# A change to a kernel

A Trainium2 kernel in raw Bass. Each change is traced through the code before it is run; then its result is given, and at the end why.

## The inputs

From the reference program:

~~~python
kernel_name = 'mk_adaln_d2_jaxref_r8_e98f23'
~~~

The reference program's inputs, by name, type and shape:

~~~text
L0_attn_x: float32 [8, 256, 128]
L0_attn_w_q: float32 [128, 1024]
L0_attn_w_kv: float32 [128, 1024]
L0_attn_w_proj: float32 [64, 1]
L0_attn_ln_local_g: float32 [64]
L0_attn_ln_local_b: float32 [64]
L0_attn_ln_global_g: float32 [64]
L0_attn_ln_global_b: float32 [64]
L0_attn_w_out: float32 [1024, 128]
L0_attn_b_out: float32 [128]
L0_ffn_gate_w: float32 [4, 128, 2730]
L0_ffn_gate_b: float32 [4, 2730]
L0_ffn_up_w: float32 [4, 128, 2730]
L0_ffn_up_b: float32 [4, 2730]
L0_ffn_down_w: float32 [4, 2730, 128]
L0_ffn_down_b: float32 [4, 128]
L0_ffn_router_w: float32 [128, 4]
L0_c: float32 [8, 128]
L0_wmod: float32 [128, 768]
L1_attn_Wq: float32 [128, 128]
L1_attn_bq: float32 [128]
L1_attn_Wk: float32 [128, 128]
L1_attn_bk: float32 [128]
L1_attn_Wv: float32 [128, 128]
L1_attn_bv: float32 [128]
L1_attn_Wo: float32 [128, 128]
L1_attn_bo: float32 [128]
L1_attn_rel_bias: float32 [32, 16]
L1_attn_W1: float32 [128, 128]
L1_attn_b1: float32 [128]
L1_attn_W2: float32 [128, 128]
L1_attn_b2: float32 [128]
L1_ffn_Wg: float32 [128, 16]
L1_ffn_w1: float32 [16, 128, 512]
L1_ffn_w2: float32 [16, 512, 128]
L1_c: float32 [8, 128]
L1_wmod: float32 [128, 768]
~~~

## The kernel

This version passes the check below. Parts that the changes do not touch are left out, as marked.

~~~python
from contextlib import ExitStack
import concourse.bass as bass
from concourse import mybir
import numpy as np
F32 = mybir.dt.float32
F32R = mybir.dt.float32r
BF16 = mybir.dt.bfloat16
U32 = mybir.dt.uint32
I32 = mybir.dt.int32
ALU = mybir.AluOpType
ACT = mybir.ActivationFunctionType
X = mybir.AxisListType.X
P = 128
NB, NT, D = 8, 256, 128
TILES = NT // P
TOK = NB * NT
H0, DH0 = 16, 64
HP = H0 // 2
INNER = H0 * DH0
# ... lines 20 to 41 left out
for _name, _width in (("ident", P), ("ones", P), ("before", P), ("mask", MCOLS), ("cosk", TILES * DH0),
                      ("sink", TILES * DH0), ("rotq", 2 * NT), ("segs", TILES * 32), ("iota", SEG),
# ... lines 44 to 47 left out
def constants():
# ... lines 49 to 61 left out
    freq = (1.0 / np.float32(10000.0) ** (np.arange(0, DH0, 2, dtype=np.float32) / np.float32(DH0))).astype(np.float32)
    angle = (np.arange(NT, dtype=np.float32)[:, None] * freq[None, :]).astype(np.float32)
    angle = np.concatenate([angle, angle], 1)
    sign = np.where(np.arange(DH0) < DH0 // 2, -1.0, 1.0)
    cos, sin = np.cos(angle.astype(np.float64)), np.sin(angle.astype(np.float64)) * sign
    put("cosk", cos.reshape(TILES, P, DH0).transpose(1, 0, 2))
    put("sink", sin.reshape(TILES, P, DH0).transpose(1, 0, 2))
    scale = float(DH0) ** -0.5
    both = np.stack([np.tile(cos.T, (2, 1)), np.tile(sin.T, (2, 1))], 1) * scale
# ... lines 71 to 80 left out
class Bank:
# ... lines 82 to 84 left out
    def index(self, name, slot):
        early = [x for x, kind in self.order if kind == "E"]
        late = [x for x, kind in self.order if kind == "L"]
        every = [x for x, _ in self.order]
        ne, nl = len(early), len(late)
        if isinstance(slot, int) and slot <= 0:
            return (slot + 1) * ne + early.index(name)
# ... lines 92 to 120 left out
def known_zero(n):
    return isinstance(n, int) and n <= 0
def layer0_attention(nc, io, keep):
    with ExitStack() as ctx:
        def sb(name, shape, dt=F32):
            return ctx.enter_context(nc.sbuf_tensor(name, shape, dt))
        def sem(name):
            return ctx.enter_context(nc.semaphore(name))
# ... lines 129 to 135 left out
        half = sb("half", [P, TILES * H0])
        wq = sb("wq", [P, 2, INNER])
        wkv = sb("wkv", [P, INNER])
        wout = sb("wout", [P, HP, D])
        wproj = sb("wproj", [P, DH0])
        lng = sb("lng", [P, 4, DH0])
# ... lines 142 to 159 left out
        kvc = sb("kvc", [P, TILES, INNER])
        V = sb("V", [P, 2, TILES, INNER])
        wmod = V[:].rearrange("p a t c -> p (a t c)")[:, 0:12 * D].rearrange("p (l n) -> p l n", l=2)
        modr = kvc[0:NB].rearrange("p t c -> p (t c)")[:, 0:12 * D].rearrange("p (l n) -> p l n", l=2)
        mean = sb("mean", [P, TILES, H0])
        ssq = sb("ssq", [P, TILES, H0])
        krs = sb("krs", [P, TILES, H0])
        lg = sb("lg", [P, TILES, H0])
        seg = sb("seg", [H0, 4, NT])
        segm = sb("segm", [H0, 3, NSEG])
        pk = sb("pk", [P, TILES, H0])
        wk = sb("wk", [P, TILES, INNER])
        gc = sb("gc", [P, 4, DH0])
        gsq = sb("gsq", [P, 4, DH0])
        gst = sb("gst", [P, 3, 4])
        gk = sb("gk", [P, 4, DH0])
        gv = sb("gv", [32, 2, HP, P])
        kT = sb("kT", [P, 2, HP, KW])
# ... lines 178 to 184 left out
        attT = sb("attT", [P, HP, NT])
# ... lines 186 to 190 left out
        h2 = sb("h2", [P, TILES, D])
        h2T = sb("h2T", [P, NT])
        rl = sb("rl", [P, TILES, 8])
        top = sb("top", [P, TILES, 8])
        topi = sb("topi", [P, TILES, 8], U32)
        topf = sb("topf", [P, TILES, 2])
        hot = sb("hot", [P, 2, TILES, E0])
        both = sb("both", [P, TILES, E0])
        seen = sb("seen", [P, TILES + 1, E0])
        pos = sb("pos", [P, TILES, E0])
        hp_ = sb("hotpos", [P, 2, TILES, E0])
        slotf = sb("slotf", [P, 2, TILES])
        ew = sb("ew", [P, 3, TILES])
        tilesf = sb("tilesf", [P, 2 * E0 + 1])
        tilesi = sb("tilesi", [P, E0], I32)
        slot_now = sb("slot_now", [P, 2, TILES], U32)
        slots, mixw = keep["slots"], keep["mixw"]
        S = ctx.enter_context(nc.psum_tensor("S", [P, 2, 512], F32))
        PT = ctx.enter_context(nc.psum_tensor("PT", [P, 2, 512], F32))
        Q = ctx.enter_context(nc.psum_tensor("Q", [P, 512], F32))
        O = ctx.enter_context(nc.psum_tensor("O", [P, 512], F32))
        A0 = ctx.enter_context(nc.psum_tensor("A0", [P, 512], F32))
        A1 = ctx.enter_context(nc.psum_tensor("A1", [P, 512], F32))
        const_in = sem("const_in"); w_in = sem("w_in"); small_in = sem("small_in")
        cast = sem("cast"); half_set = sem("half_set"); gv_zero = sem("gv_zero");
        pt_zero = sem("pt_zero"); seen_zero = sem("seen_zero"); rl_set = sem("rl_set"); zero_set = sem("zero_set")
        silu_c = sem("silu_c"); mod_mm = sem("mod_mm"); mod_step = sem("mod_step"); mod_out = sem("mod_out")
        rel_in = sem("rel_in"); rel_mm = sem("rel_mm"); rel_out = sem("rel_out"); rel_d = sem("rel_d")
        filled = sem("filled"); taken = sem("taken")
        x_in = sem("x_in"); modb_in = (sem("modb_in0"), sem("modb_in1")); wq_in = sem("wq_in")
        ln_step = sem("ln_step")
# ... lines 222 to 228 stand in the diff
        gv_in = sem("gv_in")
        q_mm = sem("q_mm"); q_rot = sem("q_rot"); q_sum = sem("q_sum")
        s_mm = sem("s_mm"); s_max = sem("s_max"); s_exp = sem("s_exp")
        pT_mm = sem("pT_mm"); pT_out = sem("pT_out")
        z_recip = sem("z_recip"); p_norm = sem("p_norm"); o_mm = sem("o_mm"); aT_out = sem("aT_out")
        r_step = sem("r_step"); ln2_rstd = sem("ln2_rstd"); h2_done = sem("h2_done")
        t_step = sem("t_step"); t_exp = sem("t_exp"); slot_out = sem("slot_out"); kv_rstd = sem("kv_rstd"); g_rstd = sem("g_rstd")
        scat = sem("scat"); count_mm = sem("count_mm"); count_out = sem("count_out")
        bank0 = Bank(sem("a0_full"), sem("a0_drained"), "kv00:E kv10:E out:L lgT:E h2T:L G:E kT2:E gkT:E pos:L")
        bank1 = Bank(sem("a1_full"), sem("a1_drained"), "hT:E kv01:E kv11:E pkT:E router:L kT0:E kT1:E kT3:E")
        where = {}
        for b, t in ((bank0, A0), (bank1, A1)):
            for name, _ in b.order:
                where[name] = (b, t)
        n_w, n_wq, n_small = 5, 4, 2
        block = ctx.enter_context(nc.Block())
        @block.sync
        def _(sp):
            sp.dma_start(cT[:], io["cT"]).then_inc(small_in, 16)
            sp.dma_start(wmod, io["wmod"].rearrange("l p n -> p l n")).then_inc(small_in, 16)
            sp.dma_start(relb[:], io["rel_bias"]).then_inc(rel_in, 16)
            sp.dma_start(bucket[:], io["bucket"]).then_inc(rel_in, 16)
            sp.dma_start(const[:], io["const"]).then_inc(const_in, 16)
            sp.dma_start(xt[:], io["x"].rearrange("(n p) d -> p n d", p=P)).then_inc(x_in, 16)
            sp.wait_ge(mod_step, 7)
            sp.dma_start(mod_d.rearrange("l b n -> b l n"), modr).then_inc(mod_out, 16)
            sp.dma_start(wkv[:], io["w_kv"]).then_inc(w_in, 16)
            sp.dma_start(wproj[:], io["w_proj"].partition_broadcast(P)).then_inc(w_in, 16)
            sp.dma_start(lng[:], io["ln"].partition_broadcast(P)).then_inc(w_in, 16)
            sp.dma_start(bout[:], io["b_out"].partition_broadcast(P)).then_inc(w_in, 16)
            sp.dma_start(rw[:], io["router_w"]).then_inc(w_in, 16)
# ... lines 260 to 262 left out
            w_halves = io["w_q"].rearrange("p (h s d) -> p h s d", s=2, d=DH0 // 2)
            q_halves = wq[:, 1].rearrange("p (h s d) -> p h s d", s=2, d=DH0 // 2)
# ... lines 265 to 272 left out
            for e in range(E0):
                sp.dma_start(io["list0"][e * TOK:(e + 1) * TOK].rearrange("(p a r) d -> p a (r d)", p=P, r=2), zero[:, None, :].broadcast_to([P, TOK // P // 2, 256])).then_inc(filled, 16)
            sp.dma_start(io["list1"][0:TOK].rearrange("(p a r) d -> p a (r d)", p=P, r=2), zero[:, None, :].broadcast_to([P, TOK // P // 2, 256])).then_inc(filled, 16)
            sp.wait_ge(gv_zero, 1)
            def pooled_values(b, bp):
                sp.wait_ge(g_norm, 3 * (b + 1))
                if not known_zero(b - 1):
                    sp.wait_ge(o_mm, HP * (b - 1))
                take_waits(sp, taken)
                for g in range(4):
                    for e in range(2):
                        sp.dma_start(gv[16 * e:16 * e + 16, bp, 2 * g:2 * g + 2, e * DH0:(e + 1) * DH0],
# ... lines 285 to 294 left out
        def _(pe):
# ... lines 296 to 319 left out
                if t == 0 and n == 0:
                    bank1.wait_emptied(pe, "hT", slot)
                bank, a = use(f"kv{t}{n}", slot)
                pe.matmul(a[:], hT[:, bp, t * P:(t + 1) * P], wkv[:, n * 512:(n + 1) * 512],
                          start=True, stop=True).then_inc(bank.full, 1)
            def lgT_mm(slot, b):
                pe.wait_ge(lg_red, 2 * (b + 1))
                bank, a = use("lgT", slot)
                for k in range(TILES):
                    mm = pe.transpose(a[0:H0, k * P:(k + 1) * P], lg[:, k, :], ident)
                mm.then_inc(bank.full, 1)
            def pkT_mm(slot, b):
                pe.wait_ge(seg_step, SEG_STEPS * (b + 1))
                bank, a = use("pkT", slot)
                take_waits(pe, taken)
                for k in range(TILES):
                    mm = pe.transpose(a[:, k * H0:(k + 1) * H0], seg[:, 2, k * P:(k + 1) * P], ident[0:H0, 0:H0])
                mm.then_inc(bank.full, 1)
            def G_mm(slot, b):
                pe.wait_ge(wk_done, 2 * (b + 1))
                bank, a = use("G", slot)
                for g in range(4):
                    for k in range(TILES):
                        mm = pe.matmul(a[32 * g:32 * g + 32, 0:256], cst("segs")[:, 32 * k:32 * k + 32],
                                       wk[:, k, 256 * g:256 * g + 256], start=(k == 0), stop=(k == TILES - 1))
                mm.then_inc(bank.full, 1)
            def gkT_mm(slot, b):
                pe.wait_ge(g_norm, 3 * (b + 1))
                bank, a = use("gkT", slot)
                for u in range(2):
                    mm = pe.transpose(a[:, u * P:(u + 1) * P], gk[:, 2 * u:2 * u + 2, :], ident)
# ... lines 351 to 357 stand in the diff
                        mm = pe.transpose(a[:, u * NT + k * P:u * NT + (k + 1) * P],
                                          V[:, bp, k, (2 * c + u) * P:(2 * c + u + 1) * P], ident)
                mm.then_inc(bank.full, 1)
            def q_proj(n, bp, hp):
                if not known_zero(n):
                    pe.wait_ge(q_rot, n)
                for s in range(2):
                    mm = pe.matmul(Q[:, s * NT:(s + 1) * NT], wq[:, s, hp * P:(hp + 1) * P], hT[:, bp, :],
                                   start=True, stop=True)
                mm.then_inc(q_mm, 1)
            def scores(n, b, bp, hp):
                if hp == 0:
                    bank1.wait_emptied(pe, "kT3", b - 1)
                    bank0.wait_emptied(pe, "gkT", b - 1)
                pe.wait_ge(q_sum, n + 1)
                if not known_zero(n):
                    pe.wait_ge(s_exp, 4 * n)
                for e, at in ((0, 0), (1, SCOLS - P)):
                    pe.matmul(S[:, e, M_AT[e]:SCOLS], identb[:], maskb[:, at:at + SCOLS - M_AT[e]], start=True, stop=False,
                              skip_group_check=True)
                for t, e, to, lo, w in ((1, 0, 0, NSEG, KEYS[1]), (1, 1, 0, 0, KEYS[1]), (0, 0, 0, NSEG, P), (0, 1, 0, 0, KEYS[0]),
                                        (0, 0, P, 0, NSEG)):
                    head = slice(e * DH0, (e + 1) * DH0)
                    mm = pe.matmul(S[:, e, S_AT[t] + to:S_AT[t] + to + w], qr[head, hp % 2, t * P:(t + 1) * P],
                                   kT[head, bp, hp, lo:lo + w], start=False, stop=(t == 0), skip_group_check=True)
                mm.then_inc(s_mm, 1)
            def pT_tr(n, hp):
                pb = hp % 2
                pe.wait_ge(p_norm, n + 1)
                if not known_zero(n):
                    pe.wait_ge(pT_out, n)
# ... lines 389 to 395 left out
            def av(n, b, bp, hp):
# ... lines 397 to 403 left out
                for kt, first, keys in ((0, 0, 0), (1, P, 2 * P)):
                    for e in range(2):
                        head = (2 * hp + e) * DH0
                        mm = pe.matmul(O[e * DH0:(e + 1) * DH0, first:NT], V[:, bp, kt, head:head + DH0],
                                       pT[:, pb, e, keys:keys + NT - first], start=False, stop=(kt == 1), skip_group_check=True)
                mm.then_inc(o_mm, 1)
            def out_mm(slot, b):
                pe.wait_ge(aT_out, 8 * (b + 1))
                bank, a = use("out", slot)
                for t in range(TILES):
                    for hp in range(HP):
                        mm = pe.matmul(a[:, t * P:(t + 1) * P], attT[:, hp, t * P:(t + 1) * P], wout[:, hp, :],
                                       start=(hp == 0), stop=(hp == HP - 1))
# ... lines 417 to 436 left out
            def slot_program(slot, bp):
                heads, early, late, _ = parts(slot)
                np_ = 1 - bp
                for hp in range(HP):
                    n = slot * HP + hp
                    if hp == 0 and early:
# ... lines 443 to 446 left out
                    if isinstance(slot, int) and slot == -1 and hp == HP - 1:
# ... lines 448 to 450 left out
                    if hp < HP - 1 and heads:
                        q_proj(n + 1, bp, hp + 1)
                    if hp == HP - 1 and early:
                        q_proj(n + 1, np_, 0)
# ... lines 455 to 458 left out
                    if early and hp == 7:
                        for c in (2, 3):
                            kT_mm(slot, slot + 1, np_, c)
                    if (late if hp < 2 else heads):
                        av(n - 2, slot if hp > 1 else slot - 1, bp if hp > 1 else np_, (hp - 2) % HP)
                    if last:
                        pT_tr(n - 1, (hp - 1) % HP)
                    if early and hp in (0, 1):
                        for k in range(2):
                            kv_mm(slot, slot + 1, np_, hp, k)
                    if early and hp == 4:
# ... lines 470 to 472 left out
                    if early and hp == 5:
                        pkT_mm(slot, slot + 1)
                    if early and hp == 6:
                        kT_mm(slot, slot + 1, np_, 0)
                        G_mm(slot, slot + 1)
                        kT_mm(slot, slot + 1, np_, 1)
                    if early and hp == 7:
                        gkT_mm(slot, slot + 1)
                    if late and hp == 7:
                        pos_mm(slot, slot - 1)
            over_slots(pe, slot_program)
            pe.wait_ge(t_step, T_STEPS * NB)
            pe.wait_ge(q_rot, NB * HP)
            pe.matmul(Q[:, 0:E0], cst("ones"), seen[:, TILES, :], start=True, stop=True).then_inc(count_mm, 1)
        @block.scalar
        def _(act):
            act.wait_ge(small_in, 16 * n_small)
            act.activation(sT[:], cT[:], ACT.Silu).then_inc(silu_c, 1)
            act.wait_ge(rel_mm, 1)
            act.copy(relt[:], Q[0:H1, :]).then_inc(rel_out, 1)
            def exponentials(n, hp):
                act.wait_ge(s_max, n + 1)
                for t in (1, 0):
                    for e in range(2):
                        act.activation(prob[:, hp % 2, prob_at(t, e):prob_at(t, e) + KEYS[t]],
                                       S[:, e, S_AT[t]:S_AT[t] + KEYS[t]], ACT.Exp,
                                       bias=negmax[:, hp % 2, t, e:e + 1],
                                       accum_out=Z[:, hp % 2, t, e:e + 1]).then_inc(s_exp, 1)
            def normalise(n, pb):
                act.wait_ge(z_recip, n + 1)
                for t in (1, 0):
                    for e in range(2):
# ... lines 505 to 510 stand in the diff
                b, l = slot + 1, slot - 1
                for hp in range(HP):
                    n = slot * HP + hp
                    if early and hp == 0:
                        bank1.wait_full(act, "hT", slot)
                        if not known_zero(b - 1):
                            act.wait_ge(q_mm, HP * (b - 1))
                        act.copy(hT[:, np_, :], A1[:, 0:NT]).then_inc(bank1.drained, 1)
                    last = heads if hp > 0 else late
                    if last:
                        normalise(n - 1, (hp - 1) % 2)
                    if heads:
                        if not (isinstance(n, int) and n < 2):
                            act.wait_ge(pT_mm, n - 1)
                        exponentials(n, hp)
                    if (late if hp < 2 else heads):
                        m = n - 2
                        act.wait_ge(o_mm, m + 1)
                        if late and hp == 2:
                            bank0.wait_full(act, "out", slot)
                        act.copy(attT[:, (hp - 2) % HP, :], O[:, 0:NT]).then_inc(aT_out, 1)
                    if last:
                        m, pb = n - 1, (hp - 1) % 2
                        act.wait_ge(pT_mm, m + 1)
                        if not (isinstance(m, int) and m < 2):
                            act.wait_ge(o_mm, m - 1)
                        act.copy(pT[:, pb, 0, :], PT[:, 0, :])
                        act.copy(pT[:, pb, 1, :], PT[:, 1, :]).then_inc(pT_out, 1)
                    if early and hp in (0, 1):
                        t = hp
                        for k, (bank, a) in enumerate(((bank0, A0), (bank1, A1))):
                            bank.wait_full(act, f"kv{t}{k}", slot)
                            if k == 0 and not known_zero(b):
                                act.wait_ge(kv_r, 2 * b + t - 1)
                            act.copy(kvraw[:, t, k * 512:(k + 1) * 512], a[:]).then_inc(bank.drained, 1)
                    if early and hp in (2, 3):
# ... lines 547 to 552 stand in the diff
                    if late and hp == 4:
                        bank0.wait_full(act, "h2T", slot)
                        if not known_zero(l):
                            bank1_router_read = T_STEPS * (l - 1) + 1
                            act.wait_ge(t_step, bank1_router_read)
                        act.copy(h2T[:], A0[:, 0:NT]).then_inc(bank0.drained, 1)
                    if early and hp == 6:
                        bank0.wait_emptied(act, "G", slot)
                        act.activation(gsq[:], gc[:], ACT.Square).then_inc(g_sq, 1)
                    if late and hp == 7:
                        act.wait_ge(t_step, T_STEPS * l + 4)
                        act.activation(ew[:, 1, :], ew[:, 0, :], ACT.Exp).then_inc(t_exp, 1)
                    if early and hp in (6, 7):
                        for c in ((0, 1) if hp == 6 else (2, 3)):
                            bank, a = where[f"kT{c}"]
                            bank.wait_full(act, f"kT{c}", slot)
                            if c == 0 and not known_zero(b - 1):
                                act.wait_ge(s_mm, HP * (b - 1))
                            act.copy(kT[:, np_, 2 * c:2 * c + 2, NSEG:KEYS[1]],
                                     a[:].rearrange("p (u k) -> p u k", u=2)).then_inc(bank.drained, 1)
            over_slots(act, slot_program)
        @block.vector
        def _(dve):
            dve.memset(PT[:], 0.0).then_inc(pt_zero, 1)
            dve.memset(gv[:], 0.0).then_inc(gv_zero, 1)
            dve.memset(slots[:, NB * TILES:, :], 0)
            dve.memset(seen[:], 0.0).then_inc(seen_zero, 1)
            dve.memset(rl[:], -3.0e38).then_inc(rl_set, 1)
            dve.memset(half[:], -0.5).then_inc(half_set, 1)
            dve.memset(zero[:], 0.0).then_inc(zero_set, 1)
            dve.wait_ge(mod_mm, 1)
            for l in range(2):
# ... lines 585 to 606 left out
            def mods(b, m):
                return modb[:, bass.ds(b, 1), m * D:(m + 1) * D].broadcast_to([P, TILES, D])
# ... lines 609 to 618 left out
                for t in range(TILES):
                    i = dve.bn_aggr(mv[:, t, :], bn[:, t, :])
                i.then_inc(ln_step, 1)
                dve.wait_ge(ln_step, 6 * b + 2)
                dve.tensor_scalar(rs[:], mv[:, :, 1], EPS, None, ALU.add).then_inc(ln_step, 1)
            def layernorm1_end(b):
                dve.wait_ge(ln_rstd, b + 1)
                if not known_zero(b):
                    bank1.wait_emptied(dve, "hT", b - 2)
                xr = rows(xt, b)
                for t in range(TILES):
                    i = dve.tensor_scalar(h[:, t, :], xr[:, t, :], mv[:, t, 0:1], rs[:, t:t + 1], ALU.subtract, ALU.mult)
                i.then_inc(ln_step, 1)
                dve.wait_ge(ln_step, 6 * b + 4)
                dve.tensor_tensor(h[:], h[:], mods(b, MCA), ALU.mult).then_inc(ln_step, 1)
                dve.wait_ge(ln_step, 6 * b + 5)
                dve.tensor_tensor(h[:], h[:], mods(b, MSA), ALU.add).then_inc(ln_step, 1)
            def heads_of(a):
                return a.rearrange("p (h d) -> p h d", d=DH0)
            def kv_rotate(slot, b, t):
                bank0.wait_emptied(dve, f"kv{t}0", slot)
                bank1.wait_emptied(dve, f"kv{t}1", slot)
                if not known_zero(b):
                    dve.wait_ge(wk_done, 2 * b)
                dve.tensor_tensor(heads_of(kvr[:, t, :]), heads_of(kvraw[:, t, :]),
                                  cst("cosk")[:, None, t * DH0:(t + 1) * DH0].broadcast_to([P, H0, DH0]),
                                  ALU.mult).then_inc(kv_a, 1)
                dve.wait_ge(kv_a, 2 * b + t + 1)
                dve.wait_ge(kv_rot, 4 * b + 2 * t + 2)
                dve.tensor_tensor(kvr[:, t, :], kvr[:, t, :], kvs[:, t, :], ALU.add).then_inc(kv_r, 1)
                dve.wait_ge(kv_r, 2 * b + t + 1)
                dve.tensor_reduce(mean[:, t, :], heads_of(kvr[:, t, :]), X, ALU.add).then_inc(kv_mean, 1)
# ... lines 651 to 657 stand in the diff
            def kv_variance(b):
                if not known_zero(b):
                    dve.wait_ge(kv_ss, 3 * b)
                for t in range(TILES):
                    dve.wait_ge(kv_sq, 2 * b + t + 1)
                    dve.tensor_reduce(ssq[:, t, :], heads_of(kvs[:, t, :]), X, ALU.add).then_inc(kv_ss, 1)
                dve.wait_ge(kv_ss, 3 * b + 2)
                dve.tensor_scalar(krs[:], ssq[:], 1.0 / DH0, EPS, ALU.mult, ALU.add).then_inc(kv_ss, 1)
            def logits(b):
                for t in range(TILES):
                    dve.wait_ge(lg_mul, 2 * b + t + 1)
                    dve.tensor_reduce(lg[:, t, :], heads_of(wk[:, t, :]), X, ALU.add).then_inc(lg_red, 1)
            def segment_softmax(slot, b):
                bank0.wait_full(dve, "lgT", slot)
                bank1.wait_emptied(dve, "pkT", slot - 1)
                by_seg = lambda a: a.rearrange("h (g s) -> h g s", s=SEG)
                dve.tensor_reduce(segm[:, 0, :], by_seg(A0[0:H0, 0:NT]), X, ALU.max).then_inc(seg_step, 1)
                dve.wait_ge(seg_step, SEG_STEPS * b + 1)
                dve.tensor_tensor(by_seg(seg[:, 0, :]), by_seg(A0[0:H0, 0:NT]),
                                  segm[:, 0, :, None].broadcast_to([H0, NSEG, SEG]),
                                  ALU.subtract).then_inc(bank0.drained, 1)
            def segment_weights(b):
                by_seg = lambda a: a.rearrange("h (g s) -> h g s", s=SEG)
                dve.wait_ge(seg_exp, b + 1)
                dve.tensor_reduce(segm[:, 1, :], by_seg(seg[:, 1, :]), X, ALU.add).then_inc(seg_step, 1)
                dve.wait_ge(seg_step, SEG_STEPS * b + 2)
                dve.reciprocal(segm[:, 2, :], segm[:, 1, :]).then_inc(seg_step, 1)
                dve.wait_ge(seg_step, SEG_STEPS * b + 3)
                dve.tensor_tensor(by_seg(seg[:, 2, :]), by_seg(seg[:, 1, :]),
                                  segm[:, 2, :, None].broadcast_to([H0, NSEG, SEG]), ALU.mult).then_inc(seg_step, 1)
            def weights_back(slot, b):
                bank1.wait_full(dve, "pkT", slot)
                if not known_zero(b):
                    dve.wait_ge(wk_done, 2 * b)
                dve.tensor_copy(pk[:], A1[:, 0:TILES * H0].rearrange("p (t h) -> p t h", t=TILES))\
                    .then_inc(bank1.drained, 1)
            def first_row_share(slot, bp):
                bank1.wait_emptied(dve, "pkT", slot)
# ... lines 696 to 702 stand in the diff
            def pooled_norm(slot, b):
                bank0.wait_full(dve, "G", slot)
                if not known_zero(b):
                    dve.wait_ge(g_norm, 3 * b)
                G4 = heads_of(A0[:, 0:256])
                dve.tensor_reduce(gst[:, 0, :], G4, X, ALU.add).then_inc(g_step, 1)
                dve.wait_ge(g_step, G_STEPS * b + 1)
                dve.scalar_tensor_tensor(out=gc[:], in0=gst[:, 0, :, None].broadcast_to([P, 4, DH0]), scalar=-1.0 / DH0,
                                         in1=G4, op0=ALU.mult, op1=ALU.add).then_inc(bank0.drained, 1)
                dve.wait_ge(g_sq, b + 1)
                dve.tensor_reduce(gst[:, 1, :], gsq[:], X, ALU.add).then_inc(g_step, 1)
                dve.wait_ge(g_step, G_STEPS * b + 2)
                dve.tensor_scalar(gst[:, 2, :], gst[:, 1, :], 1.0 / DH0, EPS, ALU.mult, ALU.add).then_inc(g_step, 1)
            def pooled_keys(slot, b, bp):
                bank0.wait_full(dve, "gkT", slot)
                if not known_zero(b - 1):
                    dve.wait_ge(s_mm, HP * (b - 1))
                for at in (0, KEYS[1]):
                    for u in range(2):
                        i = dve.tensor_copy(kT[:, bp].rearrange("p (g u) k -> p g u k", u=2)[:, :, u, at:at + NSEG],
                                            A0[:, u * P:(u + 1) * P].rearrange("p (g s) -> p g s", g=4)[:, :, 0:NSEG])
                i.then_inc(bank0.drained, 1)
            def residual(slot, b):
                bank0.wait_full(dve, "out", slot)
                if not known_zero(b):
                    dve.wait_ge(r_step, R_STEPS * b)
                dve.tensor_tensor(res[:], A0[:, 0:NT].rearrange("p (t d) -> p t d", t=TILES),
                                  bout[:, None, :].broadcast_to([P, TILES, D]), ALU.add).then_inc(bank0.drained, 1)
                bank0.wait_emptied(dve, "out", slot)
                dve.tensor_tensor(res[:], res[:], mods(b, MGA), ALU.mult).then_inc(r_step, 1)
                dve.wait_ge(r_step, R_STEPS * b + 1)
                dve.tensor_tensor(rows(x1, b), rows(xt, b), res[:], ALU.add).then_inc(r_step, 1)
# ... lines 735 to 768 left out
            def choose(slot, b):
# ... lines 770 to 786 left out
                for k in range(2):
                    i = dve.tensor_tensor(hot[:, k], cst("iota")[:, None, 0:E0].broadcast_to([P, TILES, E0]),
                                          topf[:, :, k:k + 1].broadcast_to([P, TILES, E0]), ALU.is_equal)
# ... lines 790 to 797 left out
            def list_places(slot, b):
                T = T_STEPS * b
                bank0.wait_full(dve, "pos", slot)
                dve.scalar_tensor_tensor(out=pos[:], in0=cst("iota")[:, None, 0:E0].broadcast_to([P, TILES, E0]),
# ... lines 802 to 820 left out
            def slot_program(slot, bp):
                heads, early, late, norm = parts(slot)
                np_ = 1 - bp
                b, l = slot + 1, slot - 1
                for hp in range(HP):
                    n = slot * HP + hp
                    last = heads if hp > 0 else late
                    m, pb = n - 1, (hp - 1) % 2
                    if early and hp == 5:
# ... lines 830 to 840 left out
                    if (heads if hp < HP - 1 else early):
                        rotate_queries(n + 1, (hp + 1) % 2)
                    if early and hp in (1, 2):
# ... lines 844 to 847 left out
                    if early and hp == 3:
# ... lines 849 to 852 left out
                    if early and hp == 4:
# ... lines 854 to 856 left out
                    if early and hp == 5:
                        weights_back(slot, b)
                    if early and hp == 5 and known_zero(b):
                        first_row_share(slot, np_)
# ... lines 861 to 866 left out
                    if early and hp == 6:
# ... lines 868 to 870 left out
                    if early and hp == 7:
                        pooled_keys(slot, b, np_)
# ... lines 873 to 900 left out
                dve.wait_ge(count_out, 3 + e)
                dve.tensor_tensor(tilesf[:, E0 + e + 1:E0 + e + 2], tilesf[:, E0 + e:E0 + e + 1], tilesf[:, e:e + 1],
                                  ALU.add).then_inc(count_out, 1)
            dve.wait_ge(count_out, 3 + E0)
            dve.tensor_copy(keep["ntiles"][:], tilesf[:]).then_inc(count_out, 1)
        @block.gpsimd
        def _(pool):
            pool.wait_ge(w_in, 16 * n_w)
            pool.wait_ge(const_in, 16)
            pool.wait_ge(half_set, 1)
            def heads_of(a):
                return a.rearrange("p (h d) -> p h d", d=DH0)
            def per_head(a):
                return a[:, None, :].broadcast_to([P, H0, DH0])
            def swap_rotate(slot, b, t):
                bank0.wait_emptied(pool, f"kv{t}0", slot)
                bank1.wait_emptied(pool, f"kv{t}1", slot)
                if not known_zero(b):
                    pool.wait_ge(kv_ss, 3 * b)
                to = kvs[:, t, :].rearrange("p (h s d) -> p h s d", s=2, d=DH0 // 2)
                of = kvraw[:, t, :].rearrange("p (h s d) -> p h s d", s=2, d=DH0 // 2)
                for s in range(2):
                    at = t * DH0 + s * 32
                    pool.tensor_tensor(to[:, :, s, :], of[:, :, 1 - s, :],
                                       cst("sink")[:, None, at:at + 32].broadcast_to([P, H0, 32]), ALU.mult).then_inc(kv_rot, 1)
            def logit_products(b, t):
                pool.wait_ge(kv_r, 2 * b + t + 1)
                if not known_zero(b):
                    pool.wait_ge(g_step, G_STEPS * b)
                pool.tensor_tensor(heads_of(wk[:, t, :]), heads_of(kvr[:, t, :]), per_head(wproj[:]), ALU.mult).then_inc(lg_mul, 1)
            def normalise(b, bp):
                pool.wait_ge(kv_ss, 3 * (b + 1))
# ... lines 933 to 951 stand in the diff
                bank1.wait_emptied(pool, "pkT", slot)
                for t in range(TILES):
                    pool.wait_ge(lg_red, 2 * b + t + 1)
                    pool.tensor_tensor(heads_of(wk[:, t, :]), heads_of(kvr[:, t, :]),
                                       pk[:, t, :, None].broadcast_to([P, H0, DH0]), ALU.mult).then_inc(wk_done, 1)
            def normalise_pooled(slot, b):
                pool.wait_ge(g_step, G_STEPS * (b + 1))
                pool.tensor_tensor(gst[:, 2, :], gst[:, 2, :], half[:, 0:4], ALU.pow).then_inc(g_rstd, 1)
                pool.wait_ge(g_rstd, b + 1)
                if not known_zero(b):
                    pool.wait_ge(gv_in, 128 * b)
                    bank0.wait_emptied(pool, "gkT", slot - 1)
                pool.tensor_tensor(gk[:], gc[:], gst[:, 2, :, None].broadcast_to([P, 4, DH0]), ALU.mult).then_inc(g_norm, 1)
                for k, op in ((2, ALU.mult), (3, ALU.add)):
                    pool.wait_ge(g_norm, 3 * b + k - 1)
                    pool.tensor_tensor(gk[:], gk[:], lng[:, k, None, :].broadcast_to([P, 4, DH0]), op).then_inc(g_norm, 1)
            def slot_program(slot, bp):
                heads, early, late, norm = parts(slot)
                np_ = 1 - bp
                b, l = slot + 1, slot - 1
                for hp in range(HP):
                    n = slot * HP + hp
                    if early and hp in (1, 2):
                        swap_rotate(slot, b, hp - 1)
                        logit_products(b, hp - 1)
                    if late and hp == 2:
                        pool.wait_ge(r_step, R_STEPS * l + 5)
                        pool.tensor_tensor(rs2[:], rs2[:], half[:, 0:TILES], ALU.pow).then_inc(ln2_rstd, 1)
                    if early and hp == 3:
                        normalise(b, np_)
                    if norm and hp == 4:
                        pool.wait_ge(ln_step, 6 * (slot + 2) + 3)
                        pool.tensor_tensor(rs[:], rs[:], half[:, 0:TILES], ALU.pow).then_inc(ln_rstd, 1)
                    if early and hp == 5 and not known_zero(b):
                        weigh(slot, b)
                    if early and hp == 6:
# ... lines 988 to 1009 left out
def layer0_experts(nc, io, keep):
    LAG, BUFS = 3, 4
    with ExitStack() as ctx:
# ... lines 1013 to 1016 left out
        def sem(name):
            return ctx.enter_context(nc.semaphore(name))
# ... lines 1019 to 1083 left out
        def _(pe):
# ... lines 1085 to 1101 left out
            def down(n, d):
                w, b = slice(d * P, (d + 1) * P), d % BUFS
# ... lines 1104 to 1108 left out
            def tile(e, t, n, first):
                pe.wait_ge(x_lo, n + 1)
                for c in range(CH0):
# ... lines 1112 to 1114 left out
                    w = slice(c * P, (c + 1) * P)
# ... lines 1116 to 1134 left out
        def _(act):
# ... lines 1136 to 1150 left out
            def split_high(e, n, c):
                if c < CH0 and c % 2 == 0:
                    wait_weights(act, n, e, c)
                    w = slice(c * P, (c + 1) * P)
# ... lines 1155 to 1197 left out
        def _(dve):
            dve.wait_ge(bias_in, 32)
            def split_weights(e, n, c):
                if c >= CH0:
                    return
                w = slice(c * P, (c + 1) * P)
# ... lines 1204 to 1274 left out
def layer1_attention(nc, io, keep):
    with ExitStack() as ctx:
# ... lines 1277 to 1280 left out
        def sem(name):
            return ctx.enter_context(nc.semaphore(name))
# ... lines 1283 to 1308 left out
        V = sb("V_1", [P, 2, 2, D])
# ... lines 1310 to 1349 left out
        pT_mm = sem("pT_mm"); recip = sem("recip"); p_done = sem("p_done"); pT_out = sem("pT_out"); B_mm = sem("B_mm"); B_out = sem("B_out"); o_mm = sem("o_mm")
# ... lines 1351 to 1403 left out
        def _(pe):
# ... lines 1405 to 1433 left out
            def av(n, slot, b, bp, u):
# ... lines 1435 to 1440 left out
                for e in range(2):
                    hh = 2 * pair + e
                    to = qb * D + hh * DH1
                    for kb in range(2):
                        mm = pe.matmul(O[bp][:, to:to + DH1], pT[:, u % 2, (2 * e + kb) * P:(2 * e + kb + 1) * P],
                                       V[:, bp, kb, hh * DH1:(hh + 1) * DH1], start=(kb == 0), stop=(kb == 1), skip_group_check=True)
                mm.then_inc(o_mm, 1)
# ... lines 1448 to 1517 left out
        def _(act):
# ... lines 1519 to 1521 left out
            def slot_program(slot, bp):
                heads, E, A, Bp = phases(slot)
                np_ = 1 - bp
                b, l, m = slot + 1, slot - 1, slot - 2
                for u in range(UNITS):
# ... lines 1527 to 1536 left out
                    if (heads if u >= 2 else A):
                        act.wait_ge(pT_mm, n - 1)
                        if not (isinstance(n, int) and n < 4):
                            act.wait_ge(o_mm, n - 3)
# ... lines 1541 to 1581 left out
                    if E and u == 11:
# ... lines 1583 to 1585 left out
                        act.copy(qn[:, np_, :].rearrange("p (r c) -> p r c", c=16), by_position(qkvs[:, Q_, :])).then_inc(reord, 1)
# ... lines 1587 to 1589 left out
                    if E and u == 13:
                        bankE.wait_full(act, "vT", slot)
                        if not known_zero(b - 1):
                            act.wait_ge(o_mm, UNITS * (b - 1))
                        act.copy(V[:, np_].rearrange("p k f -> p (k f)"), TE[:, 0:NT]).then_inc(bankE.drained, 1)
            over_rows(act, slot_program)
        @block.gpsimd
        def _(pool):
# ... lines 1598 to 1608 left out
            def slot_program(slot, bp):
                heads, E, A, Bp = phases(slot)
                np_ = 1 - bp
# ... lines 1612 to 1614 left out
                for u in range(UNITS):
# ... lines 1616 to 1635 left out
                    if E and u in (11, 12, 14, 15):
# ... lines 1637 to 1643 left out
                        for e in range(4):
                            hh = 4 * g + e
                            op = pool.tensor_tensor(kpad[:, np_, hh, :].rearrange("p (r c) -> p r c", c=16),
                                                    qkvs[:, K_, :].rearrange("p (c r) -> p r c", r=16),
                                                    cst("headmask")[:, hh:hh + 1, None].broadcast_to([P, 16, 16]), ALU.mult)
# ... lines 1649 to 1653 left out
        def _(dve):
# ... lines 1655 to 1657 left out
            def mods(b, m):
                return modb[:, bass.ds(b, 1), m * D:(m + 1) * D].broadcast_to([P, TILES, D])
# ... lines 1660 to 1680 left out
            def step_e(slot, b, k):
# ... lines 1682 to 1692 left out
                if k == 1:
                    weights = keep["mixw"][:, bass.ds(b * TILES, TILES), :]
                    op = dve.tensor_tensor(ya[:], ya[:], weights[:, :, :, None].broadcast_to([P, TILES, 2, D]), ALU.mult)
                elif k == 2:
                    op = dve.tensor_tensor(mixed[:], ya[:, :, 0, :], ya[:, :, 1, :], ALU.add)
                elif k == 3:
                    op = dve.tensor_tensor(mixed[:], mixed[:], modg[:, bass.ds(b, 1), :].broadcast_to([P, TILES, D]), ALU.mult)
# ... lines 1700 to 1713 left out
                elif k == 11:
                    op = dve.tensor_tensor(rows(hk, b), h[:], b2[:, 0:1, :].broadcast_to([P, TILES, D]), ALU.add)
                op.then_inc(dE, 1)
            def step_a(slot, l, lp, k):
                if k == 1:
                    dve.wait_ge(o_mm, UNITS * (l + 1))
# ... lines 1720 to 1746 left out
                elif k == 6:
                    op = dve.tensor_tensor(ab[:], a[:], b2[:, 1:2, :].broadcast_to([P, TILES, D]), ALU.add)
# ... lines 1749 to 1755 left out
            iota = cst("iota")[:, None, :].broadcast_to([P, TILES, E1])
            LOC, VALID, NEAR, BACK, AWAY = range(5)
            def step_b(slot, m, k):
# ... lines 1759 to 1799 left out
                elif k == 11:
                    op = dve.tensor_tensor(lm[:], rl[:], top[:, :, 0:1].broadcast_to([P, TILES, E1]), ALU.subtract)
                elif k == 12:
                    op = dve.tensor_tensor(hot[:], iota, topf[:, :, None].broadcast_to([P, TILES, E1]), ALU.is_equal)
# ... lines 1804 to 1899 left out
def layer1_experts(nc, io, keep):
    CH = HID1 // P
    with ExitStack() as ctx:
# ... lines 1903 to 1906 left out
        def sem(name):
            return ctx.enter_context(nc.semaphore(name))
# ... lines 1909 to 2001 left out
        def _(dve):
# ... lines 2003 to 2011 left out
            dve.tensor_tensor(gate[:].rearrange("p (b t) d -> p b t d", t=TILES), modg[:, :, None, :].broadcast_to([P, NB, TILES, D]),
                              factor[:, :, :, None].broadcast_to([P, NB, TILES, D]), ALU.mult).then_inc(gated, 1)
            dve.wait_ge(gated, 1)
            for k in range(PARTS):
                part = slice(k * PART, (k + 1) * PART)
# ... lines 2017 to 2036 left out
def layout(nc, inputs):
    a = {k: np.ascontiguousarray(v) for k, v in inputs.items()}
    laid = {
# ... lines 2040 to 2044 left out
        "w_proj": a["L0_attn_w_proj"].reshape(DH0),
# ... lines 2046 to 2098 left out
~~~

## The check

Each version is built for the chip and then run in the instruction-level simulator with its race detector on. The run must end, and the outputs must be finite and agree with the reference within bounds. A version can fail by a data race, a semaphore race, a deadlock, NaN or inf, wrong values, a read of memory that it has not written, or a refusal by the build. The simulator fills memory that was never written with NaN and refuses most reads of bytes that still belong to an earlier tile. The race detector takes semaphore waits and drains, with what follows from them, as order. Queue order serves between TensorE's matmuls and transposes, except in the row-tile case below; on another engine it does not order a compute instruction's write after an earlier compute instruction's read, whatever the distance. It also counts as data races, when nothing orders them, two engines on one PSUM bank and 32-partition quadrant, reads included; two matmuls from different row tiles of one tiling mode into one bank and quadrant; and two Pool instructions in which different Q7 cores both read or both write the same 16 partitions, the cores being counted from each operand's start partition. A wait on an engine's compute instruction covers its earlier compute instructions. Most reads of SBUF or PSUM bytes last written under another tensor's name are refused, padding included.

## Change 1, to the kernel above

~~~diff
--- before.py
+++ after.py
@@ -222,7 +222,7 @@
         ln_rstd = sem("ln_rstd")
         kv_rot = sem("kv_rot")
         kv_a = sem("kv_a"); kv_r = sem("kv_r"); kv_mean = sem("kv_mean"); kv_c = sem("kv_c")
-        kv_sq = sem("kv_sq"); kv_ss = sem("kv_ss"); kv_norm = sem("kv_norm")
+        kv_sq = sem("kv_sq"); kv_ss = sem("kv_ss"); kv_norm = sem("kv_norm"); kv_scaled = sem("kv_scaled")
         lg_mul = sem("lg_mul"); lg_red = sem("lg_red"); seg_step = sem("seg_step"); seg_exp = sem("seg_exp")
         wk_done = sem("wk_done")
         g_step = sem("g_step"); g_sq = sem("g_sq"); g_norm = sem("g_norm")
@@ -351,7 +351,7 @@
                 mm.then_inc(bank.full, 1)
             def kT_mm(slot, b, bp, c):
                 if c == 0:
-                    pe.wait_ge(kv_norm, 6 * (b + 1))
+                    pe.wait_ge(kv_norm, 4 * (b + 1))
                 bank, a = use(f"kT{c}", slot)
                 for u in range(2):
                     for k in range(TILES):
@@ -505,6 +505,14 @@
                         part = prob[:, pb, prob_at(t, e):prob_at(t, e) + KEYS[t]]
                         i = act.activation(part, part, ACT.Copy, scale=rZ[:, pb, t, e:e + 1])
                 i.then_inc(p_norm, 1)
+            def scale_values(b, bp, t):
+                act.wait_ge(kv_rstd, b + 1)
+                if not known_zero(b - 1):
+                    act.wait_ge(o_mm, HP * (b - 1))
+                for h in range(H0):
+                    head = slice(h * DH0, (h + 1) * DH0)
+                    i = act.activation(V[:, bp, t, head], kvc[:, t, head], ACT.Copy, scale=krs[:, t, h:h + 1])
+                i.then_inc(kv_scaled, 1)
             def slot_program(slot, bp):
                 heads, early, late, _ = parts(slot)
                 np_ = 1 - bp
@@ -547,6 +555,8 @@
                         t = hp - 2
                         act.wait_ge(kv_c, 2 * b + t + 1)
                         act.activation(kvs[:, t, :], kvc[:, t, :], ACT.Square).then_inc(kv_sq, 1)
+                    if early and hp in (3, 4):
+                        scale_values(b, np_, hp - 3)
                     if early and hp == 4:
                         bank0.wait_emptied(act, "lgT", slot)
                         act.activation(seg[:, 1, :], seg[:, 0, :], ACT.Exp).then_inc(seg_exp, 1)
@@ -651,7 +661,7 @@
             def kv_center(b, t):
                 dve.wait_ge(kv_mean, 2 * b + t + 1)
                 if not known_zero(b):
-                    dve.wait_ge(kv_norm, 6 * b)
+                    dve.wait_ge(kv_scaled, 2 * b)
                 dve.scalar_tensor_tensor(out=heads_of(kvc[:, t, :]), in0=mean[:, t, :, None].broadcast_to([P, H0, DH0]),
                                          scalar=-1.0 / DH0, in1=heads_of(kvr[:, t, :]), op0=ALU.mult,
                                          op1=ALU.add).then_inc(kv_c, 1)
@@ -696,7 +706,7 @@
                 for t in range(TILES):
                     dve.tensor_tensor(heads_of(wk[:, t, :]), heads_of(kvr[:, t, :]),
                                       pk[:, t, :, None].broadcast_to([P, H0, DH0]), ALU.mult).then_inc(wk_done, 1)
-                dve.wait_ge(kv_norm, 4)
+                dve.wait_ge(kv_norm, 2)
                 for t in range(TILES):
                     dve.tensor_tensor(heads_of(V[:, bp, t, :]), heads_of(V[:, bp, t, :]),
                                       lng[:, 1, None, :].broadcast_to([P, H0, DH0]), ALU.add).then_inc(kv_norm, 1)
@@ -933,19 +943,13 @@
                 pool.tensor_tensor(krs[:].rearrange("p t h -> p (t h)"), krs[:].rearrange("p t h -> p (t h)"),
                                    half[:],
                                    ALU.pow).then_inc(kv_rstd, 1)
-                pool.wait_ge(kv_rstd, b + 1)
-                if not known_zero(b - 1):
-                    pool.wait_ge(o_mm, HP * (b - 1))
-                for t in range(TILES):
-                    pool.tensor_tensor(heads_of(V[:, bp, t, :]), heads_of(kvc[:, t, :]),
-                                       krs[:, t, :, None].broadcast_to([P, H0, DH0]), ALU.mult).then_inc(kv_norm, 1)
-                for t in range(TILES):
-                    pool.wait_ge(kv_norm, 6 * b + 1 + t)
+                for t in range(TILES):
+                    pool.wait_ge(kv_scaled, 2 * b + 1 + t)
                     pool.tensor_tensor(heads_of(V[:, bp, t, :]), heads_of(V[:, bp, t, :]), per_head(lng[:, 0, :]),
                                        ALU.mult).then_inc(kv_norm, 1)
                 if not known_zero(b):
                     for t in range(TILES):
-                        pool.wait_ge(kv_norm, 6 * b + 3 + t)
+                        pool.wait_ge(kv_norm, 4 * b + 1 + t)
                         pool.tensor_tensor(heads_of(V[:, bp, t, :]), heads_of(V[:, bp, t, :]), per_head(lng[:, 1, :]),
                                            ALU.add).then_inc(kv_norm, 1)
             def weigh(slot, b):
~~~

### Trace

1. Hunks in order.
   - Semaphores: adds `kv_scaled`.
   - `kT_mm` (PE): the `kv_norm` threshold goes from 6(b+1) to 4(b+1).
   - Scalar: new `scale_values(b, bp, t)`. It does 16 Copy activations from `kvc[:, t, head]` to `V[:, bp, t, head]` with scale `krs[:, t, h:h+1]`, then one increment of `kv_scaled`.
   - Scalar `slot_program`: calls it at hp 3 (t=0) and hp 4 (t=1).
   - `kv_center` (Vector): waits `kv_scaled` 2b instead of `kv_norm` 6b.
   - `first_row_share` (Vector): `kv_norm` 4 becomes 2.
   - Pool `normalise`: drops the product kvc·krs and its waits on `kv_rstd` and `o_mm`. The lng 0 products wait `kv_scaled` 2b+1+t, and the lng 1 sums wait `kv_norm` 4b+1+t.

2. Counts of `kv_norm`. At b=0, Pool's two lng 0 products bring it to 2. `if not known_zero(b)` skips the sums on Pool, and Vector waits 2 and adds 2, giving 4. PE waits 4. At b=1 the products give 5 and 6; the sums wait 5 and 6 and bring it to 8, and PE waits 8. At b=7 the products give 29 and 30, the sums wait 29 and 30, and the end is 32 = 4·8. All agree.

3. Is `kv_norm` raced by two engines? Vector's increments 3 and 4 must precede Pool's fifth. Pool's fifth waits `kv_scaled` 3. Scalar's third increment waits `kv_rstd` 2, which Pool issues after `kv_ss` 6. Vector makes `kv_ss` 4 to 6 for b=1 after `first_row_share` of b=0 on its own program, and a wait covers an engine's earlier instructions. So the fifth is ordered after the fourth. At b≥1 only Pool increments, and the wait for 4b+1+t follows its own products in issue order.

4. Counts of `kv_scaled`: only Scalar increments it, once per t. After b it stands at 2b+2. Pool waits 2b+1, then 2b+2. `kv_center` at b≥1 waits 2b, meaning both scalings of b-1. At b=7 Pool waits 15 and 16 and Scalar reaches 16.

5. First reads by Scalar. `kvc` for t=0 and t=1 is written by `kv_center`. Scalar itself waits `kv_c` 2b+2 before the Square at hp 3, which stands just above the new call, and 2b+1 at hp 2. `krs` is written by Vector's `tensor_scalar` and then raised by Pool's pow, `.then_inc(kv_rstd, 1)`. `act.wait_ge(kv_rstd, b + 1)` covers the pow for b. Both t halves are in that one pow.

6. Overwrites after Scalar's reads. Does the next `kvc` write wait? `kv_center` of b+1 waits `kv_scaled` 2(b+1), so both scalings, and the earlier Squares on Scalar, are finished. `krs` is rewritten by `kv_variance(b+1)`, which needs `kv_sq` 2(b+1)+t+1, raised only after `kv_c` of b+1, so after `kv_center` and its wait. Pool's next pow waits `kv_ss` 3(b+2), which follows the same chain. Pool's pow of b against Vector's rewrite also closes: `kv_scaled` follows the `kv_rstd` wait.

7. Write of `V[:, bp]` at b. At b=2 it replaces the V of b=0. Scalar waits `o_mm` 8, the last value product of batch 0. The `kT_mm` transposes that read the same V sit earlier on PE, so that wait covers them. At b=7 it waits 48, batches 0 to 5, while bp holds batch 5's data. Old Pool and Vector writes of that V precede those PE reads through `kv_norm`. At b=0 and b=1 there is no `o_mm` wait. V aliases `wmod`, read by PE's modulation product. Vector waits `mod_mm` 1 near the start, and everything up to `kv_rstd` 1 descends from Vector. `wmod` is a view of V itself, so there is no foreign tensor name. `modr` lies in `kvc`, whose writer is still `kv_center`; only that writer's wait changed, and at b=0 it had none before.

8. Order of V's three writers. Scalar writes t, Pool waits `kv_scaled` 2b+1+t and multiplies in place, then the sum waits for that product. For b=0 Vector reads V after `kv_norm` 2, both products. PE's `kT_mm` waits 4(b+1), which carries Scalar's work transitively. All Pool operands here start at partition 0, so the cores keep their own partitions.

9. What did the removed waits cover besides V? Pool's own `kv_rstd` wait protected its `krs` read, which is gone. Its `o_mm` wait protected the V write; Pool's product now follows Scalar's wait through `kv_scaled`. Vector's dropped `kv_norm` 6b might have served `wk`, `kvr` or `pk`: `kv_rotate` and `weights_back` wait `wk_done` 2b for those. `mean` is rewritten after `wk_done` 2b. At b≥2 that increment follows Pool's `kv_ss` wait and hence `kv_c`; at b=1 it is Vector's own, issued after its `kv_center`. Closed.

10. Can Scalar and Pool hold each other? Take slot 1, b=2. Scalar at hp 3 (n=11) does normalise(10), exponentials(11), the `attT` copy, the `pT` copies and Square t=1, giving `kv_sq` 6. Only then does it wait `kv_rstd` 3. Pool at hp 3 has done its hp 1 and 2 work and waits `kv_ss` 9. That needs Vector's `kv_variance`, whose waits `kv_sq` 5 and 6 are met. Pool raises, Scalar scales t=0, and Pool multiplies t=0 and waits `kv_scaled` 6. Scalar at hp 4 first waits `z_recip`, `s_max`, `o_mm` and `pT_mm`; their producers are on Vector and PE.
    - PE at hp 4 needs `s_exp` 48 for scores(12), given by Scalar at hp 3. Its av(10) needs the `pT` copy of 10, also made at hp 3. pT_tr(11) needs `p_norm` 12, which Scalar makes at hp 4 before scaling t=1.
    - Pool's `ln_rstd` pow at hp 4 now comes after Scalar's hp 4 call. Its consumer `layernorm1_end` also waited behind Pool's `normalise` before.

11. Exact place of `kv_variance` in Vector's program is left out (lines 844 to 856). A cycle would need it placed after `segment_weights(b)`, since `seg_exp` now comes after the scaling in Scalar's hp 4. Pool asks for its result at hp 3, while the segment Exp is issued at hp 4. The printed lines show no such inversion.

12. Slot -1, b=0: no heads, so Scalar at hp 3 runs Square t=1 and waits `kv_rstd` 1. The pow needs `kv_ss` 3 and Pool's start waits, none of them on Scalar's later work. `known_zero(-1)` skips `o_mm`. Late work at r_step 5 on Pool's hp 2 rests on the `out` bank, for which PE waits `aT_out` 8(b+1). The eighth copy of a batch is made at Scalar's hp 1 of the next slot, ahead of the new waits.

13. Legality and values. The Trainium skill's ScalarE page gives `func(scale * in + bias)` with a `[128,1]` pointer scale, and says copy stands in every table set. Source and target are SBUF fp32 [128, 64], the scale [128, 1]. Heads 0 to 15 cover columns 0 to 1023. The result kvc·krs is the same fp32 product, then ·lng0 and +lng1 as before. No SBUF is added, and one semaphore is small against the 256 on the core, of which some are reserved.

14. Weighing. The riskiest new access is Scalar's write of `V[:, bp]` against PE's reads of batch b-2; `act.wait_ge(o_mm, HP * (b - 1))` closes it. The reads of `krs` and `kvc` are closed by `dve.wait_ge(kv_scaled, 2 * b)`. What remains is the placement of the hidden Vector calls, or a hidden `kv_norm` wait. The forecast is a pass.

Verdict before the run: it passes the check (chance of passing: 88 in 100).

### Result

The version passed the check. It also gave the right result on a Trainium2 chip.

## Why change 1 passed

A near version failed with a semaphore race:

~~~text
SemaphoreRace: Pool (I-5709) waits for semaphore $133 kv_norm >= 2, which can be met by Pool (I-5707) (incremented it to 2) and also by Activation (I-2380) (incremented it to 3): on hardware the wait may pass after either.
~~~

From that version to this one:

~~~diff
--- before.py
+++ after.py
@@ -223,5 +223,5 @@
         kv_rot = sem("kv_rot")
         kv_a = sem("kv_a"); kv_r = sem("kv_r"); kv_mean = sem("kv_mean"); kv_c = sem("kv_c")
-        kv_sq = sem("kv_sq"); kv_ss = sem("kv_ss"); kv_norm = sem("kv_norm")
+        kv_sq = sem("kv_sq"); kv_ss = sem("kv_ss"); kv_norm = sem("kv_norm"); kv_scaled = sem("kv_scaled")
         lg_mul = sem("lg_mul"); lg_red = sem("lg_red"); seg_step = sem("seg_step"); seg_exp = sem("seg_exp")
         wk_done = sem("wk_done")
@@ -352,5 +352,5 @@
             def kT_mm(slot, b, bp, c):
                 if c == 0:
-                    pe.wait_ge(kv_norm, 6 * (b + 1))
+                    pe.wait_ge(kv_norm, 4 * (b + 1))
                 bank, a = use(f"kT{c}", slot)
                 for u in range(2):
@@ -513,5 +513,5 @@
                     head = slice(h * DH0, (h + 1) * DH0)
                     i = act.activation(V[:, bp, t, head], kvc[:, t, head], ACT.Copy, scale=krs[:, t, h:h + 1])
-                i.then_inc(kv_norm, 1)
+                i.then_inc(kv_scaled, 1)
             def slot_program(slot, bp):
                 heads, early, late, _ = parts(slot)
@@ -662,5 +662,5 @@
                 dve.wait_ge(kv_mean, 2 * b + t + 1)
                 if not known_zero(b):
-                    dve.wait_ge(kv_norm, 6 * b)
+                    dve.wait_ge(kv_scaled, 2 * b)
                 dve.scalar_tensor_tensor(out=heads_of(kvc[:, t, :]), in0=mean[:, t, :, None].broadcast_to([P, H0, DH0]),
                                          scalar=-1.0 / DH0, in1=heads_of(kvr[:, t, :]), op0=ALU.mult,
@@ -707,5 +707,5 @@
                     dve.tensor_tensor(heads_of(wk[:, t, :]), heads_of(kvr[:, t, :]),
                                       pk[:, t, :, None].broadcast_to([P, H0, DH0]), ALU.mult).then_inc(wk_done, 1)
-                dve.wait_ge(kv_norm, 4)
+                dve.wait_ge(kv_norm, 2)
                 for t in range(TILES):
                     dve.tensor_tensor(heads_of(V[:, bp, t, :]), heads_of(V[:, bp, t, :]),
@@ -945,10 +945,10 @@
                                    ALU.pow).then_inc(kv_rstd, 1)
                 for t in range(TILES):
-                    pool.wait_ge(kv_norm, 6 * b + 1 + t)
+                    pool.wait_ge(kv_scaled, 2 * b + 1 + t)
                     pool.tensor_tensor(heads_of(V[:, bp, t, :]), heads_of(V[:, bp, t, :]), per_head(lng[:, 0, :]),
                                        ALU.mult).then_inc(kv_norm, 1)
                 if not known_zero(b):
                     for t in range(TILES):
-                        pool.wait_ge(kv_norm, 6 * b + 3 + t)
+                        pool.wait_ge(kv_norm, 4 * b + 1 + t)
                         pool.tensor_tensor(heads_of(V[:, bp, t, :]), heads_of(V[:, bp, t, :]), per_head(lng[:, 1, :]),
                                            ALU.add).then_inc(kv_norm, 1)
~~~

The easiest place to break is Pool's in-place multiply of `V[:, bp, t, :]` by `lng[:, 0, :]`. It must start only after Scalar has scaled that same t. Here `pool.wait_ge(kv_scaled, 2 * b + 1 + t)` counts Scalar's increments alone, so at b=0 the value 2 can come only from the t=1 scaling.

In the near version `i.then_inc(kv_norm, 1)` on Scalar shared a counter with Pool's products. At b=0 Scalar's t=0 scaling gives 1 and Pool's t=0 product adds one. Pool's wait for t=1, `kv_norm >= 2`, could then be met by Pool's own product (I-5707, to 2) or by Activation (I-2380, incremented to 3). The message names both. The first does not show that V's t=1 half has been scaled.

The rule comes from the message: a wait that different increments can meet, with nothing ordering them, is a semaphore race. The split leaves four `kv_norm` increments per batch, hence 4(b+1) on PE, 4b+1+t for the sums and 2 in `first_row_share`. `kv_center` waits `kv_scaled` 2b, which covers Scalar's reads of `kvc`. The write over batch b-2's values is held by `act.wait_ge(o_mm, HP * (b - 1))`. In the passing kernel before the change, Pool made both scaling and product, so at b=0 its own issue order fixed each count that its product waited for.

The trace in hindsight. The forecast was right. Steps 3 and 4 decided it: `kv_scaled` has one incrementing engine, and Vector's two `kv_norm` increments at b=0 come before Pool's fifth. Steps 2, 6 and 7 close the counts, the overwrites of `kvc` and `krs`, and the reuse of V. Recounted, the counts hold. Step 11 is too narrow in one sentence: a cycle would not need `kv_variance` after `segment_weights(b)`, since placing it after any Vector wait on work that Scalar issues after the `kv_rstd` wait, such as the hp 4 exponentials, would also close one. The step also rested on left-out lines for where `kv_variance` is called, and step 10 partly on producers not followed; the pass settles that no deadlock arises in the simulator, and the chip run completed with the right result.

To carry over. When one stage of a chain moves to another engine, check whether its increments still share a semaphore with the stage that waits on them; if the two engines' increments are unordered, a threshold that either engine's increment can meet no longer names the producer. Then recount every threshold of both semaphores, first-batch exceptions included.
